# A change to a kernel

A Trainium2 kernel in raw Bass. Each change is traced through the code before it is run; then its result is given, and at the end why.

## The inputs

The reference program's inputs, by name, type and shape:

~~~text
L0_attn_x: float32 [8, 512, 512]
L0_attn_qkv_w: float32 [1536, 512]
L0_attn_qkv_norm_w: float32 [512]
L0_attn_proj_w: float32 [512, 512]
L0_attn_proj_norm_w: float32 [512]
L0_attn_norm_w: float32 [512]
L0_attn_s: float32 [16]
L0_ffn_W1: float32 [2048, 512]
L0_ffn_W2: float32 [512, 2048]
L0_ffn_W3: float32 [2048, 512]
~~~

## The kernel

This version passes the check below. Parts that the changes do not touch are left out, as marked.

~~~python
from contextlib import ExitStack
import numpy as np
import concourse.bass as bass
from concourse import mybir
ALU = mybir.AluOpType
ACT = mybir.ActivationFunctionType
AX = mybir.AxisListType
F32 = mybir.dt.float32
F16 = mybir.dt.float16
I32 = mybir.dt.int32
P = 128
EXPONENT = 0x7F800000
# ... lines 13 to 22 left out
def macaron_kernel(nc, x, qkv_w, qkv_norm_w, proj_w, proj_norm_w, norm_w, s, w1, w2, w3, out):
    B, T, D = x.shape
    H = w1.shape[0]
    HEADS = s.shape[0]
    HD = D // HEADS
    TT = T // P
    KT = D // P
    HT = H // P
# ... lines 31 to 36 left out
    FOURTHS = 4
    BUTTERFLIES = HT.bit_length() - 2
    CHUNKS = 4
    TERNS = 4
    FORKED = 4
    HALF_D, HALF_H, HALF_T = D // 2, H // 2, T // 2
# ... lines 43 to 45 left out
    with ctx:
        def sb(name, shape, dt=F32):
            return ctx.enter_context(nc.sbuf_tensor(name, shape, dt))
        def sem(name):
            return ctx.enter_context(nc.semaphore(name))
        w1t = sb("w1t", [P, 2, KT, H], F16)
        w3t = sb("w3t", [P, 2, KT, H], F16)
        w2t = sb("w2t", [P, HT, 2, D], F16)
# ... lines 54 to 63 left out
        tern = cent[:].rearrange("p b d -> p (b d)").bitcast(F16).rearrange("p (r d) -> p r d", d=D)
# ... lines 65 to 70 left out
        at, offsets, start = {}, {}, 0
# ... lines 72 to 91 left out
        x1_dram = nc.dram_tensor("x1_dram", [B, P, TT, D], F32, kind="Internal").ap()
        x2_dram = nc.dram_tensor("x2_dram", [B, P, TT, D], F32, kind="Internal").ap()
        hid_dram = nc.dram_tensor("hid_dram", [HT, P, 2, T], F16, kind="Internal").ap()
        unit_dram = nc.dram_tensor("unit_dram", [2 * B, 7, P, 2, D], F16, kind="Internal").ap()
# ... lines 96 to 102 stand in the diff
        spare = at["yt"][:, 3 * D:4 * D]
        SUMS, EARLY_SUMS = 2 * (HT // 2) * 2, 17
# ... lines 105 to 107 left out
        def sum_tile(i):
            home = sum_home(i)
            if i % 2 == 0:
                return [home[:, HALF_D * m:HALF_D * (m + 1)].rearrange("p (k d) -> p k d", k=2) for m in range(2)]
            return [home[:, 7 * HALF_D:8 * HALF_D].rearrange("p (k d) -> p k d", k=2), sum_extra[:]]
        def sum_parts(i):
            return sum_home(i)[:, D:D + 5 * P].bitcast(F16).rearrange("p (u a d) -> p u a d", u=5, a=2)
        def sum_turned(i):
            return sum_home(i)[:, D + 5 * P:D + 10 * P].bitcast(F16).rearrange("p (u a d) -> p u a d", u=5, a=2)
        def sum_piece(i):
            j, rest = divmod(i, 4)
            return (j,) + divmod(rest, 2)
# ... lines 120 to 124 left out
        wst = work[:, first:first + 16 * D].rearrange("p (r d) -> p r d", r=16)
# ... lines 126 to 137 left out
        w2_parts = [v.bitcast(F16).rearrange("p (j a d) -> p j a d", a=2, d=P)
# ... lines 139 to 154 left out
        half = table[:, 72:76]
        ffn_unscale = table[:, 76:77]
# ... lines 157 to 179 left out
        rows = small[:, 0:64].rearrange("p (i j m) -> p i j m", i=2, j=HT)
# ... lines 181 to 191 left out
        d_bank = [bank(f"d_bank{t}") for t in range(TT)]
        a_bank = [bank("a_bank0"), bank("a_bank1")]
        pair_bank = [a_bank, [g_bank, l_bank]]
        x_first = [sem(f"x_first{t}") for t in range(TT)]
        x_loaded, y_stored = sem("x_loaded"), sem("y_stored")
        g_ready, l_ready, d_ready = sem("g_ready"), sem("l_ready"), sem("d_ready")
# ... lines 198 to 210 left out
        x1_stored, x2_stored, x1_fetched = sem("x1_stored"), sem("x2_stored"), sem("x1_fetched")
        hid_stored = [sem("hid_stored0"), sem("hid_stored1")]
        landed = [sem(f"landed{j}") for j in range(HT)]
# ... lines 214 to 223 stand in the diff
        k_hi, k_lo, k_turned, kd_f32, kd_hi, kd_lo = sem("k_hi"), sem("k_lo"), sem("k_turned"), sem("kd_f32"), sem("kd_hi"), sem("kd_lo")
# ... lines 225 to 227 left out
        rows_loaded, x_next_loaded = sem("rows_loaded"), sem("x_next_loaded")
# ... lines 229 to 235 stand in the diff
        w_hi, w_lo = sem("w_hi"), sem("w_lo")
# ... lines 237 to 245 stand in the diff
        decay_top, decay_fit = sem("decay_top"), sem("decay_fit")
        ORDER = [("ffn1", 0), ("ffn1", 1), ("ffn1", 2), ("ffn1", 3), ("ffn2", 0), ("ffn1", 4), ("ffn2", 1), ("ffn2", 2),
                 ("ffn1", 5), ("ffn2", 3), ("ffn1", 6), ("ffn2", 4), ("ffn1", 7), ("ffn2", 5), ("ffn2", 6), ("ffn2", 7)]
        PER = 3 * HT
        def add(slots, at, steps):
            slots.setdefault(at, []).extend(steps)
        def feed_forward(n, slots):
            base = PER * (n - 2)
            which, batch = ORDER[n]
            finish = [("resid", t) for t in range(TT)]
            steps = [("begin", n)]
            for j in range(HT):
# ... lines 258 to 265 left out
                steps += slots.get(base + 3 * j + 2, [])
            return steps
# ... lines 268 to 273 stand in the diff
            return 7 * (2 * chunk + mat) + PRODUCTS.index(name) + 1
        def region_at(chunk, region):
            return 4 * chunk + REGIONS.index(region) + 1
        def forked_feed_forward(n, slots):
            base = PER * (n - 2)
            steps = []
# ... lines 280 to 292 stand in the diff
                        own += [("operand", (n + 1, name))]
# ... lines 294 to 313 stand in the diff
        def norm_steps(key):
# ... lines 315 to 318 left out
        def attention_slots():
            slots, taken = {}, {}
# ... lines 321 to 325 left out
            for b in range(B):
# ... lines 327 to 351 left out
                norm(end + 11 + TT, ("ffn2", b))
            add(slots, 3, [("early", 3)])
            for at, b in ((39, 3), (109, 4), (253, 5), (343, 6), (461, 7)):
# ... lines 355 to 361 stand in the diff
            return slots
        FIRST_NORM, PERIOD, GROUP_PERIOD, LAST_SHIFT = -13, 78, 12, 4
        SUM_SLOT, LATER_SUM_SLOT = -14, 49
        SCALED = [slice(0, 1), slice(1, 2)] + [slice(j, j + 2) for j in range(2, HT, 2)]
        def scaled(j):
            return 1 + next(n for n, js in enumerate(SCALED) if j < js.stop)
        def first_steps(slots):
            key = ("ffn1", 0)
# ... lines 370 to 375 left out
            for i, part in enumerate(norm_steps(("ffn1", 1))):
# ... lines 377 to 408 left out
            for i, part in enumerate(norm_steps(("ffn1", 2))):
# ... lines 410 to 441 left out
        USES, COPIED, NORM, LN_NORM, FETCHED, fills, copies, written = {}, {}, {}, {}, {}, [0, 0], [0, 0], 0
        PLAIN, UNIT, UNITS_DONE, PLAIN_DONE = {}, {}, {}, {}
        for step, arg in STEPS:
            COPIED[step, arg] = tuple(copies)
            use = bank_use(step, arg)
# ... lines 447 to 461 left out
            elif step == "begin":
                current = ORDER[arg][0]
# ... lines 464 to 470 stand in the diff
            return COPIED[step, arg][b]
# ... lines 472 to 483 left out
        def splits(chunk, region):
            c = chunk % CHUNKS
            if c == 0 and region < 2:
                return [(slice(HALF_T * q, HALF_T * (q + 1)), q) for q in range(2)]
            return [(slice(0, T), 2 * c + (HT // 2 if region > 1 else 0))]
# ... lines 489 to 495 stand in the diff
            return first_hid[j] if n == 0 else hid[:, j % 2]
        block = ctx.enter_context(nc.Block())
        @block.sync
        def _(sp):
# ... lines 500 to 502 left out
            def quarter(q):
                src = qkv_w[q * D:(q + 1) * D, :] if q < 3 else proj_w
                return src.rearrange("(c p) d -> p c d", p=P)
            def load_quarter(q):
                for half in range(2):
                    rows_h = slice(2 * half, 2 * half + 2)
                    if q:
                        sp.wait_ge(q_sum, 2 * q - 1 + half)
                    sp.dma_start(qst[:, rows_h, :], quarter(q)[:, rows_h, :]).then_inc(qst_loaded[half], 16)
            def load_w2(t, half):
                cols = slice(half * H // 2, (half + 1) * H // 2)
                sp.dma_start(w2n[:, t, cols], w2[P * t:P * (t + 1), cols]).then_inc(w2_loaded[t], 16)
            for t in range(TT):
                sp.dma_start(xin[:, t, :], x[0, P * t:P * (t + 1), :]).then_inc(x_first[t], 16)
            for j in range(1, STAGES):
                load_chunk(j)
# ... lines 519 to 526 stand in the diff
                    n = f.n
                elif step == "wprep":
                    c, m = divmod(arg, 2)
                    sp.wait_ge(w_lo, arg + 1)
                    sp.dma_start_transpose((w1t, w3t)[m][:, :, :, P * c:P * (c + 1)].rearrange("p a k h -> p (a k) h"),
                                           w_parts[arg % 4].rearrange("p a d -> p (a d)")).then_inc(w_turned[arg % 4], 16)
# ... lines 533 to 541 left out
                elif step == "next_q":
                    sp.wait_ge(ln_norm, TT * (NORM["ffn1", 1] + 1))
                    load_quarter(0)
                elif step == "next_x":
                    sp.wait_ge(q_sum, 2 * FOURTHS)
                    sp.dma_start(x_next, x[arg].rearrange("(t p) d -> p t d", p=P)).then_inc(x_next_loaded, 16)
                elif step == "qsum" and arg[1] and arg[0] < FOURTHS - 1:
                    load_quarter(arg[0] + 1)
                elif step == "w2split":
# ... lines 551 to 567 stand in the diff
                elif step == "reload":
# ... lines 569 to 579 left out
                    sp.dma_start(second_hid[j], hid_dram[j]).then_inc(landed[j], 16)
                elif step == "resid" and f.which == "ffn1":
                    if arg == TT - 1:
                        sp.wait_ge(res_done, TT * (n + 1))
                        sp.dma_start(x1_dram[f.batch], x1).then_inc(x1_stored, 16)
# ... lines 585 to 631 stand in the diff
                    if nf > FORKED:
                        sp.wait_ge(p_done, product_at(chunk_of(nf, 0) - 1, 1, name))
                    elif u < 4:
                        sp.wait_ge(l_ready, HT * (nf - 1))
                        sp.wait_ge(sum_stored, 16 * SUMS)
                    else:
                        sp.wait_ge(l_ready, HT * nf)
                    for b in range(2):
                        sp.wait_ge(u_stored[b], 16 * 4 * (UNIT[ORDER[nf]] + 1))
                    unit = {1: 0, 5: 3, 6: 6, 2: 1, 7: 5, 3: 2, 4: 4}[name]
                    sp.dma_start_transpose(operand[u].rearrange("p (e t) -> p e t", t=P),
                                           unit_dram[nf, unit].rearrange("p i e -> p (i e)")).then_inc(operand_landed[u], 16)
                elif step in ("umix", "ulow"):
                    key, i = arg
                    nf, first_round = ORDER.index(key), 0 if step == "umix" else 2
                    for b in range(2):
                        sp.wait_ge(u_lo, 8 * UNIT[key] + 4 * i + first_round + b + 1)
                        parts = halves[:, b].rearrange("p a d -> p (a d)")
                        if step == "umix" and b == 1:
                            sp.dma_start(unit_dram[nf, 2, :, i, :], parts[:, 0:D]).then_inc(u_stored[b], 16)
                        else:
                            units = slice(0, 2) if step == "umix" else slice(3 + 2 * b, 5 + 2 * b)
                            sp.dma_start(unit_dram[nf, units, :, i, :].rearrange("u p e -> p u e"),
                                         parts.rearrange("p (u e) -> p u e", u=2)).then_inc(u_stored[b], 16)
                    if step == "ulow" and i == 1 and key[0] == "ffn1" and key[1] < B - 1:
# ... lines 657 to 673 stand in the diff
                    if i:
# ... lines 675 to 691 stand in the diff
                    for t in (TT - 2, TT - 1):
                        b, _ = filled("proj", (arg, t))
                        sp.wait_ge(a_free[b], copied("proj", (arg, t), b) + 1)
                    sp.dma_start(x2_dram[arg], x2).then_inc(x2_stored, 16)
# ... lines 696 to 720 left out
                elif step == "split":
# ... lines 722 to 725 left out
                    if key[0] == "ffn1":
                        target = operand_of(ORDER.index(key))
                        if key[1] == 3:
                            sp.wait_ge(sum_stored, 16 * EARLY_SUMS)
                    sp.dma_start_transpose(target[:, :, :, P * t:P * (t + 1)].rearrange("p a k t -> p (a k) t"), turned
# ... lines 731 to 739 stand in the diff
            def link(ins):
# ... lines 741 to 746 left out
            nc.gpsimd.memset(half[:], -0.5).then_inc(pool_const, 1)
# ... lines 748 to 753 stand in the diff
                    pool.wait_ge(ln_veps, m + 1)
                    if m:
                        pool.wait_ge(ln_norm, TT * m)
                    nc.gpsimd.tensor_tensor(rstd[:], veps[:], half[:], ALU.pow).then_inc(ln_rstd, 1)
# ... lines 758 to 766 left out
                elif step == "fly":
                    t, st = arg
                    src, dst = (w2n[:, t, :], w2f[t]) if st % 2 == 0 else (w2f[t], w2n[:, t, :])
                    if st == 0:
# ... lines 771 to 773 left out
                        else:
                            pool.wait_ge(l_ready, HT)
# ... lines 776 to 781 left out
                    if st < BUTTERFLIES - 1:
# ... lines 783 to 788 stand in the diff
                elif step == "decay":
                    pool.wait_ge(w_ss, 2 * HT)
                    pool.wait_ge(w2_ss, 4 * KT)
# ... lines 792 to 801 left out
        def _(act):
# ... lines 803 to 811 left out
            def hid_free(chunk):
                if chunk:
                    act.wait_ge(part_ready, TT * chunk)
                else:
                    act.wait_ge(d_ready, TT * FORKED)
                    act.wait_ge(lo_ready, HT * FORKED)
            for step, arg in STEPS:
# ... lines 819 to 825 left out
                elif step == "w2sum":
                    t, part = divmod(arg, 2)
# ... lines 828 to 830 left out
                elif step == "wprep":
                    j, m = divmod(arg, 2)
                    act.wait_ge(w_sc, scaled(j))
                    if arg >= 4:
                        act.wait_ge(w_turned[arg % 4], 16 * (arg // 4))
                    nc.scalar.activation(w_parts[arg % 4][:, 0, :], stage[:, j % STAGES, m, :], ACT.Copy,
                                         scale=row_sc[:, j, m:m + 1]).then_inc(w_hi, 1)
                elif step == "w2split":
# ... lines 839 to 841 left out
                    if arg < 2:
                        act.wait_ge(w_turned[2 + arg], 16 * 2 * HT // 4)
# ... lines 844 to 850 stand in the diff
                    act.wait_ge(w2_had, arg + 1)
                    for half, j in enumerate((arg, arg + HT // 2)):
                        nc.scalar.activation(w2t[:, j, 0, :], pair_bank[arg % 2][half][:], ACT.Copy, scale=f2[:, j:j + 1]
                                             ).then_inc(w2_final_hi, 1)
                elif step == "decay":
                    act.wait_ge(decay_rates, 3)
                    act.wait_ge(ln_norm, TT * (NORM["ffn1", 2] + 1))
# ... lines 858 to 868 left out
                    nc.scalar.activation(mask[:], mask[:], ACT.Copy, scale=decay_bound[:]).then_inc(decay_fit, 1)
# ... lines 870 to 876 stand in the diff
                    j = arg
                    if n == 0:
                        act.wait_ge(w_sc, scaled(j))
                    act.wait_ge(g_ready, n * HT + (j + 1))
# ... lines 881 to 941 left out
                elif step == "product":
                    chunk, mat, name = arg
                    if name == 1:
                        act.wait_ge(p_done, product_at(chunk, mat, 1))
                        if mat:
                            act.wait_ge(s_gate, region_at(chunk, 2))
                        elif chunk:
                            act.wait_ge(s_hid, region_at(chunk - 1, 2))
                        else:
                            act.wait_ge(res_done, TT * FORKED)
                        for cols, j in splits(chunk, 0):
                            ins = nc.scalar.activation(d_bank[0][:, cols], g_bank[:, cols], ACT.Copy, scale=ratio[:, j, mat:mat + 1])
# ... lines 954 to 967 stand in the diff
                                act.wait_ge(summed, 2 * chunk + 1)
                            else:
                                act.wait_ge(p_done, product_at(chunk, 0, name))
                            if chunk:
                                act.wait_ge(s_lo, region_at(chunk - 1, region))
                            else:
                                act.wait_ge(l_ready, HT * FORKED)
# ... lines 975 to 1040 left out
        def _(dve):
# ... lines 1042 to 1072 left out
            for step, arg in STEPS:
# ... lines 1074 to 1175 left out
                elif step == "product":
                    chunk, mat, name = arg
                    group = 2 * chunk + mat
# ... lines 1179 to 1192 left out
                    if mat == 1:
                        for what, region in {2: (("linear", 0),), 3: (("linear", 3), ("low", 0), ("linear", 1)),
# ... lines 1195 to 1200 left out
                            else:
                                dve.wait_ge(p_done, product_at(chunk, 1, name))
                            dve.wait_ge(s_gate, region_at(chunk, region))
                            for cols, j in splits(chunk, region):
                                scale = l_rest[:, j:j + 1] if region else l_first[:, j:j + 1]
                                ins = nc.vector.scalar_tensor_tensor(out=gate_s[region][:, cols], in0=source(1, region)[:, cols], scalar=scale,
                                                                     in1=gate_s[region][:, cols], op0=ALU.mult, op1=ALU.mult)
                            ins.then_inc(s_hid, 1)
# ... lines 1209 to 1223 stand in the diff
                    nc.vector.tensor_scalar(s_row[:], s_row[:], -1.0, None, ALU.mult).then_inc(decay_rates, 1)
# ... lines 1225 to 1255 left out
                elif step == "qprep":
                    r = arg
                    if r == 0:
# ... lines 1259 to 1265 stand in the diff
                    nc.vector.scalar_tensor_tensor(out=signs, in0=wst[:, r, :], scalar=0.5, in1=negative, op0=ALU.is_gt,
                                                   op1=ALU.subtract).then_inc(q_tern, 1)
                elif step == "qsum":
                    q, part = arg
                    dve.wait_ge(qst_loaded[part], 16 * (q + 1))
# ... lines 1271 to 1371 left out
                elif step == "prep":
                    key, t = arg
                    m = NORM[key]
                    src = norm_source(key)[:, t, :]
# ... lines 1376 to 1382 stand in the diff
                        dve.wait_ge(u_lo, 8 * UNITS_DONE[key])
# ... lines 1384 to 1396 left out
                elif step == "turn":
                    t = arg[1]
                    b, fill = filled(step, arg)
                    dst = xt[:, :, :, P * t:P * (t + 1)]
# ... lines 1401 to 1512 left out
        def _(pe):
# ... lines 1514 to 1520 left out
            for step, arg in STEPS:
# ... lines 1522 to 1530 left out
                elif step == "w2pair":
                    i, banks = arg, pair_bank[arg % 2]
# ... lines 1533 to 1539 stand in the diff
                    else:
# ... lines 1541 to 1547 left out
                elif step in ("gate", "lin"):
                    j = arg
                    src = f.x
                    wt, dst, done = (w1t, g_bank, g_ready) if step == "gate" else (w3t, l_bank, l_ready)
# ... lines 1552 to 1557 left out
                                pe.wait_ge(flipped[t % 2], flips(("ffn1", f.batch), t))
# ... lines 1559 to 1588 left out
                elif step == "product":
                    chunk, mat, name = arg
                    c, u = chunk % CHUNKS, PRODUCTS.index(name)
                    w = (w1t, w3t)[mat]
                    if c == 0 and mat == 0:
# ... lines 1594 to 1601 stand in the diff
                        elif chunk:
                            pe.wait_ge(s_hid, region_at(chunk - 1, 0))
                        else:
                            pe.wait_ge(gate_ready, HT * FORKED)
# ... lines 1606 to 1616 left out
                    dst = {1: g_bank, 2: g_bank, 5: l_bank, 6: d_bank[0], 7: d_bank[0], 4: d_bank[0], 3: d_bank[1]}[name]
                    x_unit = operand[u].rearrange("p (i a k t) -> p i a k t", i=2, a=2, k=2)
                    for q in range(2):
                        j = 2 * c + q
                        for k in range(2):
                            for wp, xp in ((0, 0), (0, 1), (1, 0)):
# ... lines 1623 to 1626 left out
                                ins = nc.tensor.matmul(dst[:, HALF_T * q:HALF_T * (q + 1)].rearrange("p (i t) -> p i t", i=2), weights,
                                                       x_unit[:, :, xp, k, :], start=(name in (1, 5) and q == 0 and k == 0 and wp == xp),
# ... lines 1629 to 1638 stand in the diff
                        pe.wait_ge(res_done, TT * FORKED)
                    half, off = t // 2, P * (t % 2)
                    for m in range(2):
# ... lines 1642 to 1648 stand in the diff
                    key, t = arg
                    b = take(step, arg)
# ... lines 1651 to 1662 left out
                elif step in ("q", "k"):
                    a, g = arg
                    b = take(step, arg)
                    if step == "q" and g == 0:
                        for t in (2, 3):
# ... lines 1668 to 1674 stand in the diff
                            ins = nc.tensor.matmul(a_bank[b][:], wqkv[:, k, col:col + P], zt[:, part, k, :],
                                                   start=(k == 0 and part == 0), stop=(k == KT - 1 and part == 1))
# ... lines 1677 to 1699 left out
                elif step == "pv":
# ... lines 1701 to 1713 left out
                    for h in range(HG):
                        col = P * c + HD * h
# ... lines 1716 to 1746 left out
~~~

## The check

Each version is built for the chip and then run in the instruction-level simulator with its race detector on. The run must end, and the outputs must be finite and agree with the reference within bounds. A version can fail by a data race, a semaphore race, a deadlock, NaN or inf, wrong values, a read of memory that it has not written, or a refusal by the build. The simulator fills memory that was never written with NaN and refuses most reads of bytes that still belong to an earlier tile. The race detector takes semaphore waits and drains, with what follows from them, as order. Queue order serves between TensorE's matmuls and transposes, except in the row-tile case below; on another engine it does not order a compute instruction's write after an earlier compute instruction's read, whatever the distance. It also counts as data races, when nothing orders them, two engines on one PSUM bank and 32-partition quadrant, reads included; two matmuls from different row tiles of one tiling mode into one bank and quadrant; and two Pool instructions in which different Q7 cores both read or both write the same 16 partitions, the cores being counted from each operand's start partition. A wait on an engine's compute instruction covers its earlier compute instructions. Most reads of SBUF or PSUM bytes last written under another tensor's name are refused, padding included.

## Change 1, to the kernel above

~~~diff
--- before.py
+++ after.py
@@ -96,7 +96,8 @@
         sum_dram = nc.dram_tensor("sum_dram", [2, CHUNKS, 5, P, 2, 2, 2, P], F16, kind="Internal").ap()
         gate_s = [w3t[:, 0, i, HALF_H:H].bitcast(F32) for i in range(4)]
         res_rows = w3t[:, 1, :, HALF_H:H].bitcast(F32)
-        ring = [w1t[:, i // 4, i % 4, HALF_H:H] for i in range(8)]
+        RING = 7
+        ring = [w1t[:, i // 4, i % 4, HALF_H:H] for i in range(RING)]
         hid_s = work[:, offsets["hid"]:offsets["hid"] + 4 * D].bitcast(F16).rearrange("p (r a t) -> p r a t", r=4, a=2)
         operand = ([xt_whole[:].bitcast(F16)[:, 2 * D * u:2 * D * (u + 1)] for u in range(4)]
                    + [at["yt"].bitcast(F16)[:, 2 * D * u:2 * D * (u + 1)] for u in range(3)])
@@ -214,10 +215,12 @@
         x1_back = [sem(f"x1_back{t}") for t in range(TT)]
         u_hi, u_lo, u_mixed = sem("u_hi"), sem("u_lo"), sem("u_mixed")
         u_stored = [sem("u_stored0"), sem("u_stored1")]
-        ring_landed, operand_landed = landed[0:8], landed[8:15]
+        operand_landed = landed[0:7]
+        ring_landed = [sem(f"ring_landed{i}") for i in range(RING)]
+        res_landed = [sem("res_landed0"), sem("res_landed1")]
         p_done, forked, shared, summed = sem("p_done"), sem("forked"), sem("shared"), sem("summed")
         s_gate, s_hid, s_hi, s_lo = sem("s_gate"), sem("s_hid"), sem("s_hi"), sem("s_lo")
-        part_ready, part_added, res_loaded = sem("part_ready"), sem("part_added"), sem("res_loaded")
+        part_ready, part_added = sem("part_ready"), sem("part_added")
         sum_loaded = [sem("sum_loaded0"), sem("sum_loaded1")]
         sum_hi, sum_lo, sum_mixed = sem("sum_hi"), sem("sum_lo"), sem("sum_mixed")
         sum_flipped, sum_stored, sums_fit = sem("sum_flipped"), sem("sum_stored"), sem("sums_fit")
@@ -229,7 +232,6 @@
         w_loaded = [sem(f"w_loaded{b}") for b in range(STAGES)]
         w2_loaded = [sem(f"w2_loaded{t}") for t in range(KT)]
         qst_loaded = [sem("qst_loaded0"), sem("qst_loaded1")]
-        wst_loaded = [sem(f"wst_loaded{q}") for q in range(FOURTHS)]
         pool_const, dve_const, act_const = sem("pool_const"), sem("dve_const"), sem("act_const")
         pool_chain, dve_chain = sem("pool_chain"), sem("dve_chain")
         w_ss, w_sc = sem("w_ss"), sem("w_sc")
@@ -237,9 +239,8 @@
         w_turned = [sem(f"w_turned{b}") for b in range(4)]
         w2_ss, w2_but, w2_f = sem("w2_ss"), sem("w2_but"), sem("w2_f")
         w2_tops, w2_tops_turned, w2_top, w2_all = sem("w2_tops"), sem("w2_tops_turned"), sem("w2_top"), sem("w2_all")
-        w2_hi, w2_lo, w2_turned = sem("w2_hi"), sem("w2_lo"), [sem(f"w2_turned{b}") for b in range(4)]
+        w2_hi, w2_lo = sem("w2_hi"), sem("w2_lo")
         w2_had, w2_final_hi, w2_final_lo = sem("w2_had"), sem("w2_final_hi"), sem("w2_final_lo")
-        q_turned = [sem(f"q_turned{b}") for b in range(TERNS)]
         q_sum, q_all, q_scales, q_scaled, q_tern = (sem("q_sum"), sem("q_all"), sem("q_scales"), sem("q_scaled"),
                                                     sem("q_tern"))
         decay_numbers, decay_rates, decay_exp = sem("decay_numbers"), sem("decay_rates"), sem("decay_exp")
@@ -268,6 +269,9 @@
         PRODUCTS = (1, 5, 6, 2, 7, 3, 4)
         SUMMED = (5, 6, 7, 3, 4)
         REGIONS = (0, 3, 1, 2)
+        PART_TILES = (2, 3, 0, 1)
+        def x1_stores(b):
+            return 16 * (b + 1 + max(0, b + 1 - FORKED))
         def chunk_of(n, c):
             return CHUNKS * (n - FORKED) + c
         def product_at(chunk, mat, name):
@@ -280,13 +284,13 @@
             if n == FORKED:
                 for i, name in enumerate(PRODUCTS):
                     steps += [("operand", (n, name)), ("ring", i)]
-                steps += [("ring", 7), ("rows", n)]
+                steps += [("rows", (n, 0)), ("rows", (n, 1))]
             for c in range(CHUNKS):
                 chunk, at = chunk_of(n, c), base + PER // CHUNKS * c
                 def product(mat, name):
                     own = [("product", (chunk, mat, name))]
                     if name in SUMMED:
-                        later = 5 * (2 * chunk + mat) + SUMMED.index(name) + 8
+                        later = 5 * (2 * chunk + mat) + SUMMED.index(name) + RING
                         if later < 10 * CHUNKS * (2 * B - FORKED):
                             own += [("ring", later)]
                     if mat == 1 and c == CHUNKS - 1 and n < 2 * B - 1:
@@ -294,20 +298,20 @@
                     return own
                 def slot(i):
                     return slots.get(at + i, [])
-                steps += product(0, 1) + slot(0) + product(0, 5)
-                if n == FORKED and c == 0:
-                    steps += [("begin", n - 1), ("down", HT - 1)] + [("resid", t) for t in range(TT)]
-                steps += product(0, 6) + product(0, 2) + slot(1) + product(0, 7) + product(0, 3) + slot(2) + product(0, 4) + slot(3)
-                for t in range(TT):
-                    if chunk:
-                        steps += [("part", (chunk - 1, t))]
-                    steps += slot(4 + t)
-                steps += product(1, 1) + slot(8) + product(1, 5) + product(1, 6) + product(1, 2) + slot(9)
-                if c == 0 and n > FORKED:
-                    steps += [("rows", n)]
-                steps += product(1, 7) + product(1, 3) + slot(10) + product(1, 4) + [("lows", chunk)] + slot(11)
+                for mat in range(2):
+                    def part(i):
+                        return [("part", (chunk - 1, 2 * mat + i))] if chunk else []
+                    steps += product(mat, 1) + product(mat, 5)
+                    if n == FORKED and c == mat == 0:
+                        steps += [("begin", n - 1), ("down", HT - 1)] + [("resid", t) for t in range(TT)]
+                    steps += slot(6 * mat) + slot(6 * mat + 1) + part(0) + slot(6 * mat + 2)
+                    steps += product(mat, 6) + product(mat, 2) + slot(6 * mat + 3) + part(1) + slot(6 * mat + 4)
+                    steps += product(mat, 7) + product(mat, 3)
+                    if c == 0 and n > FORKED:
+                        steps += [("rows", (n, mat))]
+                    steps += product(mat, 4) + ([("lows", chunk)] if mat else []) + slot(6 * mat + 5)
             if n == 2 * B - 1:
-                steps += [("part", (chunk, t)) for t in range(TT)]
+                steps += [("part", (chunk, i)) for i in range(TT)]
             return steps
         def unit_norm(key):
             return key[0] in ("ffn1", "ffn2") and ORDER.index(key) >= FORKED
@@ -355,7 +359,7 @@
                 norm(at, ("ffn1", b))
             for i in range(SUMS):
                 at = SUM_SLOT + 3 * i if i < EARLY_SUMS else LATER_SUM_SLOT + 3 * (i - EARLY_SUMS)
-                add(slots, at - 1, [("sload", i)])
+                add(slots, at - 4 if i not in (0, EARLY_SUMS) else at - 1, [("sload", i)])
                 add(slots, at, [("smix", i)])
                 add(slots, at + 1, [("ssplit", i)])
                 add(slots, at + 3, [("sstore", i)])
@@ -464,7 +468,7 @@
             elif step == "resid" and arg == TT - 1 and current == "ffn1":
                 written += 1
             elif step == "fetch":
-                FETCHED[arg] = max(written, arg + 1)
+                FETCHED[arg] = max(16 * written, x1_stores(arg))
         def filled(step, arg):
             return USES[step, arg]
         def copied(step, arg, b):
@@ -489,7 +493,7 @@
         def second_rows(key):
             return flow if key == ("ffn2", 0) else spare
         def fifth(mat):
-            return hid_s[:, 3].rearrange("p a t -> p (a t)").bitcast(F32) if mat else gate_s[3]
+            return w1t[:, 1, 3, HALF_H:H].bitcast(F32) if mat else gate_s[3]
         def source(mat, region):
             return fifth(mat) if region == 3 else [g_bank, d_bank[1], d_bank[0]][region][:]
         def hidden(n, j):
@@ -519,8 +523,6 @@
             sp.dma_start(x_next, x[1].rearrange("(t p) d -> p t d", p=P)).then_inc(x_next_loaded, 16)
             x_tiles = x.rearrange("b (t p) d -> (b t) p d", p=P)
             out_tiles = out.rearrange("b (t p) d -> (b t) p d", p=P)
-            w_sums = [mat.rearrange("(m j p) (k h d) -> j h m p k d", m=2, p=P, k=2, d=P) for mat in (w1, w3)]
-            row_sets = {"ffn1": x.rearrange("b (t p) d -> b p t d", p=P), "ffn2": x2_dram}
             for step, arg in STEPS:
                 if step == "begin":
                     f = FeedForward(arg)
@@ -551,17 +553,17 @@
                     t, q = divmod(arg, CHUNKS)
                     sp.wait_ge(w2_lo, arg + 1)
                     sp.dma_start_transpose(w2t[:, CHUNKS * q:CHUNKS * (q + 1), :, P * t:P * (t + 1)].rearrange("p j a d -> p (j a) d"),
-                                           w2_parts[arg % 4].rearrange("p j a d -> p (j a d)")).then_inc(w2_turned[arg % 4], 16)
+                                           w2_parts[arg % 4].rearrange("p j a d -> p (j a d)")).then_inc(w_turned[arg % 4], 16)
                     if arg == KT * CHUNKS - 1:
                         for w in range(FOURTHS):
-                            sp.dma_start(wst[:, 4 * w:4 * w + 4, :], quarter(w)).then_inc(wst_loaded[w], 16)
+                            sp.dma_start(wst[:, 4 * w:4 * w + 4, :], quarter(w)).then_inc(x_first[w], 16)
                 elif step == "qprep":
                     r = arg
                     sp.wait_ge(q_tern, r + 1)
                     if r == 0:
                         sp.wait_ge(d_step, 8)
                     dst, col = (wqkv, r) if r < QKV_T else (wproj, r - QKV_T)
-                    sp.dma_start_transpose(dst[:, :, P * col:P * (col + 1)], tern[:, r % TERNS, :]).then_inc(q_turned[r % TERNS], 16)
+                    sp.dma_start_transpose(dst[:, :, P * col:P * (col + 1)], tern[:, r % TERNS, :]).then_inc(w_turned[r % TERNS], 16)
                 elif step == "low" and n == 1:
                     sp.wait_ge(lo_ready, HT + arg + 1)
                     sp.dma_start(hid_dram[arg], spill[arg % 2]).then_inc(hid_stored[arg % 2], 16)
@@ -585,47 +587,21 @@
                         if f.batch < B - 1:
                             sp.dma_start(xin[:], x_tiles[bass.ds((f.batch + 1) * TT, TT)].rearrange("t p d -> p t d")
                                          ).then_inc(x_loaded, 16)
-                elif step == "part":
-                    chunk, t = arg
-                    if chunk % CHUNKS < CHUNKS - 1:
-                        continue
+                elif step == "part" and arg[0] % CHUNKS == CHUNKS - 1 and arg[1] % 2 and ORDER[FORKED + arg[0] // CHUNKS][1] < B - 1:
+                    chunk, i = arg
                     which, batch = ORDER[FORKED + chunk // CHUNKS]
-                    if which == "ffn2" and batch == B - 1:
-                        sp.wait_ge(part_added, TT * chunk + t + 1)
-                        sp.dma_start(out_tiles[batch * TT + t], res_rows[:, t, :]).then_inc(y_stored, 16)
-                    elif t == TT - 1 and which == "ffn2":
-                        sp.wait_ge(part_added, TT * (chunk + 1))
-                        sp.dma_start(out_tiles[bass.ds(batch * TT, TT)].rearrange("t p d -> p t d"), res_rows).then_inc(y_stored, 16)
-                    elif t == TT - 1 and batch < B - 1:
-                        sp.wait_ge(part_added, TT * (chunk + 1))
-                        sp.dma_start(x1_dram[batch], res_rows).then_inc(x1_stored, 16)
-                elif step == "rows":
-                    nf = arg
-                    which, batch = ORDER[nf - 1]
-                    if nf == FORKED:
-                        sp.wait_ge(l_ready, HT * nf)
-                    elif which == "ffn2":
-                        sp.wait_ge(y_stored, 16 * (batch + 1))
-                    elif batch < B - 1:
-                        sp.wait_ge(x1_stored, 16 * (batch + 1))
-                    else:
-                        sp.wait_ge(part_added, TT * chunk_of(nf, 0))
-                    which, batch = ORDER[nf]
-                    if which == "ffn2":
-                        sp.wait_ge(x2_stored, 16 * (batch + 1))
-                    sp.dma_start(res_rows, row_sets[which][batch]).then_inc(res_loaded, 16)
-                elif step == "ring":
-                    group, i = divmod(arg, 5)
-                    chunk, mat = divmod(group, 2)
-                    if arg < 8:
-                        sp.wait_ge(g_ready, HT * FORKED)
-                        sp.wait_ge(sum_stored, 16 * SUMS)
-                    else:
-                        used, k = divmod(arg - 8, 5)
-                        sp.wait_ge(p_done, product_at(used // 2, used % 2, SUMMED[k]))
-                    unit = {5: 3, 6: 0, 7: 2, 3: 1, 4: 4}[SUMMED[i]]
-                    sp.dma_start(ring[arg % 8], sum_dram[mat, chunk % CHUNKS, unit].rearrange("p q k a h -> p (q k a h)")
-                                 ).then_inc(ring_landed[arg % 8], 16)
+                    pair = slice(PART_TILES[i - 1], PART_TILES[i] + 1)
+                    if batch < B - 1:
+                        sp.wait_ge(part_added, TT * chunk + i + 1)
+                        if which == "ffn2":
+                            sp.dma_start(out_tiles[bass.ds(batch * TT + pair.start, 2)].rearrange("t p d -> p t d"),
+                                                res_rows[:, pair, :]).then_inc(y_stored, 16)
+                        else:
+                            sp.dma_start(x1_dram[batch, :, pair, :], res_rows[:, pair, :]).then_inc(x1_stored, 16)
+                elif step == "part" and arg[0] == CHUNKS * (2 * B - FORKED) - 1:
+                    i, t = arg[1], PART_TILES[arg[1]]
+                    sp.wait_ge(part_added, TT * arg[0] + i + 1)
+                    sp.dma_start(out_tiles[(B - 1) * TT + t], res_rows[:, t, :]).then_inc(y_stored, 16)
                 elif step == "operand":
                     nf, name = arg
                     u = PRODUCTS.index(name)
@@ -657,17 +633,6 @@
                         sp.wait_ge(ln_norm, TT * (NORM[key] + 1))
                         sp.dma_start(xin[:], x_tiles[bass.ds((key[1] + 1) * TT, TT)].rearrange("t p d -> p t d")
                                      ).then_inc(x_loaded, 16)
-                elif step == "sload":
-                    i = arg
-                    j, m, h = sum_piece(i)
-                    if i == 0:
-                        sp.wait_ge(q_tern, 16)
-                    elif i == EARLY_SUMS:
-                        sp.wait_ge(l_ready, HT * 3)
-                    if i >= 2:
-                        sp.wait_ge(sum_lo, 3 * (i - 1))
-                    for half, tile in enumerate(sum_tile(i)):
-                        sp.dma_start(tile, w_sums[m][j, h, half]).then_inc(sum_loaded[i % 2], 16)
                 elif step == "ssplit":
                     i = arg
                     sp.wait_ge(sum_lo, 3 * (i + 1))
@@ -675,17 +640,11 @@
                         sp.wait_ge(sum_stored, 16 * i)
                     sp.dma_start_transpose(sum_turned(i).rearrange("p u a d -> p (u a) d"),
                                            sum_parts(i).rearrange("p u a d -> p (u a d)")).then_inc(sum_flipped, 16)
-                elif step == "sstore":
-                    i = arg
-                    j, m, h = sum_piece(i)
-                    sp.wait_ge(sum_flipped, 16 * (i + 1))
-                    sp.dma_start(sum_dram[m, j // 2, :, :, j % 2, h].rearrange("u p a d -> p u (a d)"),
-                                 sum_turned(i).rearrange("p u a d -> p u (a d)")).then_inc(sum_stored, 16)
                 elif step == "early":
                     sp.wait_ge(x1_stored, 16 * 2)
                     sp.dma_start(x1, x[arg].rearrange("(t p) d -> p t d", p=P)).then_inc(x_next_loaded, 16)
                 elif step == "fetch":
-                    sp.wait_ge(x1_stored, 16 * FETCHED[arg])
+                    sp.wait_ge(x1_stored, FETCHED[arg])
                     sp.wait_ge(ln_norm, TT * (NORM[("ffn1", 3) if arg == 1 else ("qkv", arg - 1)] + 1))
                     sp.dma_start(x1, x1_dram[arg]).then_inc(x1_fetched, 16)
                 elif step == "keep":
@@ -731,9 +690,9 @@
                                            ).then_inc(flipped[t % 2], 16)
                     if key[0] == "o" and key[1] < B - 1:
                         if t == 0:
-                            sp.wait_ge(x1_stored, 16 * (key[1] + 1))
+                            sp.wait_ge(x1_stored, x1_stores(key[1]))
                         sp.dma_start(x2[:, t, :], x1_dram[key[1], :, t, :]).then_inc(x1_back[t], 16)
-            sp.wait_ge(y_stored, 16 * (B - 1 + TT))
+            sp.wait_ge(y_stored, 16 * (2 * (B - 1) + TT))
         @block.gpsimd
         def _(pool):
             chain = [0]
@@ -748,6 +707,8 @@
             nc.gpsimd.iota(junk[:, 2 * P:3 * P].bitcast(I32), [[0, P]], base=0, channel_multiplier=1).then_inc(pool_const, 1)
             nc.gpsimd.iota(junk[:, 3 * P:4 * P].bitcast(I32), [[1, P]], base=0, channel_multiplier=0).then_inc(pool_const, 1)
             pool.wait_ge(pool_const, 4)
+            w_sums = [mat.rearrange("(m j p) (k h d) -> j h m p k d", m=2, p=P, k=2, d=P) for mat in (w1, w3)]
+            row_sets = {"ffn1": x.rearrange("b (t p) d -> b p t d", p=P), "ffn2": x2_dram}
             for step, arg in STEPS:
                 if step == "stat":
                     m = NORM[arg]
@@ -783,6 +744,51 @@
                         link(ins)
                     else:
                         ins.then_inc(w2_but, 1)
+                elif step == "rows":
+                    nf, side = arg
+                    which, batch = ORDER[nf - 1]
+                    if nf == FORKED:
+                        pool.wait_ge(l_ready, HT * nf)
+                    elif which == "ffn2":
+                        pool.wait_ge(y_stored, 16 * (2 * batch + side + 1))
+                    elif batch < B - 1:
+                        pool.wait_ge(x1_stored, x1_stores(batch) - 16 * (1 - side))
+                    else:
+                        pool.wait_ge(part_added, TT * (chunk_of(nf, 0) - 1) + 2 * (side + 1))
+                    which, batch = ORDER[nf]
+                    if which == "ffn2":
+                        pool.wait_ge(x2_stored, 16 * (batch + 1))
+                    pair = slice(PART_TILES[2 * side], PART_TILES[2 * side] + 2)
+                    nc.gpsimd.dma_start(res_rows[:, pair, :], row_sets[which][batch][:, pair, :]).then_inc(res_landed[side], 16)
+                elif step == "ring":
+                    group, i = divmod(arg, 5)
+                    chunk, mat = divmod(group, 2)
+                    if arg < RING:
+                        pool.wait_ge(g_ready, HT * FORKED)
+                        pool.wait_ge(sum_stored, 16 * SUMS)
+                    else:
+                        used, k = divmod(arg - RING, 5)
+                        pool.wait_ge(p_done, product_at(used // 2, used % 2, SUMMED[k]))
+                    unit = {5: 3, 6: 0, 7: 2, 3: 1, 4: 4}[SUMMED[i]]
+                    nc.gpsimd.dma_start(ring[arg % RING], sum_dram[mat, chunk % CHUNKS, unit].rearrange("p q k a h -> p (q k a h)")
+                                 ).then_inc(ring_landed[arg % RING], 16)
+                elif step == "sload":
+                    i = arg
+                    j, m, h = sum_piece(i)
+                    if i == 0:
+                        pool.wait_ge(q_tern, 16)
+                    elif i == EARLY_SUMS:
+                        pool.wait_ge(l_ready, HT * 3)
+                    if i >= 2:
+                        pool.wait_ge(sum_lo, 3 * (i - 1))
+                    for side, tile in enumerate(sum_tile(i)):
+                        nc.gpsimd.dma_start(tile, w_sums[m][j, h, side]).then_inc(sum_loaded[i % 2], 16)
+                elif step == "sstore":
+                    i = arg
+                    j, m, h = sum_piece(i)
+                    pool.wait_ge(sum_flipped, 16 * (i + 1))
+                    nc.gpsimd.dma_start(sum_dram[m, j // 2, :, :, j % 2, h].rearrange("u p a d -> p u (a d)"),
+                                 sum_turned(i).rearrange("p u a d -> p u (a d)")).then_inc(sum_stored, 16)
                 elif step == "qmean":
                     pool.wait_ge(q_sum, 2 * FOURTHS)
                     nc.gpsimd.partition_all_reduce(asum_all, asum, P, bass.bass_isa.ReduceOp.add).then_inc(q_all, 1)
@@ -844,7 +850,7 @@
                     elif arg < 4:
                         act.wait_ge(flipped[arg - 2], flips(("ffn1", 1), arg))
                     else:
-                        act.wait_ge(w2_turned[arg % 4], 16 * (arg // 4))
+                        act.wait_ge(w_turned[arg % 4], 16 * 8 + 16 * (arg // 4))
                     nc.scalar.activation(w2_parts[arg % 4][:, :, 0, :], w2f[t][:, D * q:D * (q + 1)].rearrange("p (j d) -> p j d", d=P), ACT.Copy,
                                          scale=w2_scale[:]).then_inc(w2_hi, 1)
                 elif step == "w2pair":
@@ -870,7 +876,7 @@
                 elif step == "qscale":
                     act.wait_ge(q_scales, 1)
                     for r in (2 * arg, 2 * arg + 1):
-                        act.wait_ge(wst_loaded[r // 4], 16)
+                        act.wait_ge(x_first[r // 4], 32)
                         part = 6 if r < QKV_T else 7
                         nc.scalar.activation(wst[:, r, :], wst[:, r, :], ACT.Copy, scale=tiny[:, part:part + 1]).then_inc(q_scaled, 1)
                 elif step == "gate":
@@ -954,14 +960,14 @@
                         ins.then_inc(forked, 1)
                     elif name == 5:
                         act.wait_ge(p_done, product_at(chunk, mat, 5))
-                        if mat:
-                            hid_free(chunk)
+                        if chunk and mat:
+                            act.wait_ge(s_hid, region_at(chunk - 1, 3))
                         elif chunk:
                             act.wait_ge(s_lo, region_at(chunk - 1, 3))
                         else:
                             act.wait_ge(l_ready, HT * FORKED)
                         nc.scalar.copy(fifth(mat), l_bank[:]).then_inc(forked, 1)
-                    regions = {2: (0,), 3: (3, 1), 4: (2,)}.get(name, ())
+                    regions = ({2: (0,), 3: (3, 1), 4: (2,)}, {3: (0, 3, 1), 4: (2,)})[mat].get(name, ())
                     for region in regions:
                         if mat == 0:
                             if region == 3:
@@ -1209,15 +1215,16 @@
                 elif step == "lows":
                     forked_low(arg, 2)
                 elif step == "part":
-                    chunk, t = arg
-                    dve.wait_ge(part_ready, TT * chunk + t + 1)
-                    if chunk % CHUNKS == 0 and t == 0:
-                        dve.wait_ge(res_loaded, 16 * (chunk // CHUNKS + 1))
+                    chunk, i = arg
+                    t = PART_TILES[i]
+                    dve.wait_ge(part_ready, TT * chunk + i + 1)
+                    if chunk % CHUNKS == 0 and i % 2 == 0:
+                        dve.wait_ge(res_landed[i // 2], 16 * (chunk // CHUNKS + 1))
                     last_first = ORDER[FORKED + chunk // CHUNKS] == ("ffn1", B - 1) and chunk % CHUNKS == CHUNKS - 1
                     dst = x1 if last_first else res_rows
                     if chunk % CHUNKS:
-                        dve.wait_ge(part_added, TT * (chunk - 1) + t + 1)
-                    nc.vector.scalar_tensor_tensor(out=dst[:, t, :], in0=d_bank[2 + t % 2][:], scalar=ffn_unscale[:],
+                        dve.wait_ge(part_added, TT * (chunk - 1) + i + 1)
+                    nc.vector.scalar_tensor_tensor(out=dst[:, t, :], in0=d_bank[2 + i % 2][:], scalar=ffn_unscale[:],
                                                    in1=res_rows[:, t, :], op0=ALU.mult, op1=ALU.add).then_inc(part_added, 1)
                 elif step == "decay":
                     dve.wait_ge(rows_loaded, 16 * 4)
@@ -1259,7 +1266,7 @@
                         for t in (2, 3):
                             dve.wait_ge(flipped[t % 2], flips(("ffn1", 2), t))
                     elif r >= TERNS:
-                        dve.wait_ge(q_turned[r % TERNS], 16 * (r // TERNS))
+                        dve.wait_ge(w_turned[r % TERNS], 16 * 12 + 16 * (r // TERNS))
                     dve.wait_ge(q_scaled, r + 1)
                     signs, negative = tern[:, r % TERNS, :], tern[:, TERNS + r % 2, :]
                     link(nc.vector.tensor_scalar(negative, wst[:, r, :], -0.5, None, ALU.is_lt))
@@ -1376,7 +1383,7 @@
                     dve.wait_ge(ln_rstd, m + 1)
                     if (key, t) == (("qkv", 0), 0):
                         for r in range(TERNS):
-                            dve.wait_ge(q_turned[r], 16 * 16 // TERNS)
+                            dve.wait_ge(w_turned[r], 16 * 12 + 16 * 16 // TERNS)
                     if t and m:
                         dve.wait_ge(ln_lo, TT * PLAIN[key] + t)
                     elif UNITS_DONE[key]:
@@ -1533,7 +1540,7 @@
                     if i == 0:
                         pe.wait_ge(dve_const, 2)
                         for b in range(4):
-                            pe.wait_ge(w2_turned[b], 16 * KT * CHUNKS // 4)
+                            pe.wait_ge(w_turned[b], 16 * 8 + 16 * KT * CHUNKS // 4)
                     elif i == 1:
                         pe.wait_ge(gate_ready, 2 * HT)
                         pe.wait_ge(hfull_ready, 2 * HT)
@@ -1594,8 +1601,8 @@
                         pe.wait_ge(operand_landed[u], 16 * (chunk // CHUNKS + 2))
                     if name in SUMMED:
                         i = 5 * (2 * chunk + mat) + SUMMED.index(name)
-                        pe.wait_ge(ring_landed[i % 8], 16 * (i // 8 + 2))
-                        unit = ring[i % 8].rearrange("p (q k a h) -> p q k a h", q=2, k=2, a=2)
+                        pe.wait_ge(ring_landed[i % RING], 16 * (i // RING + 1))
+                        unit = ring[i % RING].rearrange("p (q k a h) -> p q k a h", q=2, k=2, a=2)
                     if name == 1:
                         if mat:
                             pe.wait_ge(s_gate, region_at(chunk, 0))
@@ -1629,10 +1636,10 @@
                                                        stop=(k == 1 and wp == 1), skip_group_check=True)
                     ins.then_inc(p_done, 1)
                 elif step == "part":
-                    chunk, t = arg
-                    c, use = chunk % CHUNKS, TT * chunk + t
-                    if t == 0:
-                        pe.wait_ge(s_lo, 4 * (chunk + 1))
+                    chunk, i = arg
+                    c, use, t = chunk % CHUNKS, TT * chunk + i, PART_TILES[i]
+                    if i % 2 == 0:
+                        pe.wait_ge(s_lo, 4 * chunk + (4 if i else 3))
                     if use >= 2:
                         pe.wait_ge(part_added, use - 1)
                     else:
@@ -1642,7 +1649,7 @@
                         for q in range(2):
                             j, cols = HT // 2 * m + 2 * c + q, slice(HALF_T * q + off, HALF_T * q + off + P)
                             for hp, wp in ((0, 0), (0, 1), (1, 0)):
-                                ins = nc.tensor.matmul(d_bank[2 + t % 2][:], hid_s[:, 2 * m + half, hp, cols], w2t[:, j, wp, :],
+                                ins = nc.tensor.matmul(d_bank[2 + i % 2][:], hid_s[:, 2 * m + half, hp, cols], w2t[:, j, wp, :],
                                                        start=(m == 0 and q == 0 and hp == wp), stop=(m == 1 and q == 1 and hp == 1))
                     ins.then_inc(part_ready, 1)
                 elif step == "turn":
@@ -1668,7 +1675,7 @@
                             pe.wait_ge(flipped[t % 2], flips(("qkv", a), t))
                         if a == 0:
                             for r in range(TERNS):
-                                pe.wait_ge(q_turned[r], 16 * 16 // TERNS)
+                                pe.wait_ge(w_turned[r], 16 * 12 + 16 * 16 // TERNS)
                     col = "qk".index(step) * D + P * g
                     for k in range(KT):
                         for part in range(2):
~~~

### Trace

1. The diff, in order.
- `ring` shrinks from 8 slots to `RING = 7`. The freed `w1t[:, 1, 3, HALF_H:H]` becomes `fifth(1)`, formerly `hid_s[:, 3]`.
- `operand_landed` becomes `landed[0:7]`. `ring_landed` (7) and `res_landed` (2) are new; `res_loaded`, `wst_loaded`, `w2_turned` and `q_turned` go, their counts moving to `x_first` and `w_turned`.
- `PART_TILES = (2, 3, 0, 1)` and `x1_stores` are new. `rows` is split into two sides, and parts are interleaved with products.
- `sload` comes earlier. `rows`, `ring`, `sload` and `sstore` move from the SP queue to gpsimd.
- Forked stores of `res_rows` go out as pairs, two increments on `x1_stored` or `y_stored` per batch.
- ACT drops `hid_free` at name 5 and moves region 0 to name 3 for mat 1. PE and DVE `part` use the new order and waits.

2. Merged `w_turned` counts. There are 16 chunks, so `wprep` has 32 steps, 8 per slot, value 128. `w2split` has 16, 4 per slot, reaching 192; `qprep` has 16, reaching 256. The waits agree: `w2split` arg 4 waits 128+16 = 144, arg 15 waits 176, `w2pair` 0 waits 192, `qprep` r = 4 waits 208, and the q steps wait 256. Could a later family fill an earlier wait? The butterflies wait `l_ready, HT`, after every chunk of the first feed-forward. The q transposes wait `d_step, 8`, and a down product needs finished `w2t`, which `w2pair` writes. The PE waits on the first chunks are in left-out lines; nothing printed contradicts the order.

3. `x_first[w]` gets 16 at the start and 16 from `wst`; `act.wait_ge(x_first[r // 4], 32)` asks for both. The second load follows `w2_lo` of the last split, long after the first norm. The counts fit.

4. `operand_landed[u]` still waits `16 * (chunk // CHUNKS + 2)`: one `reload` increment, then one per forked pass, the same for `landed[0:7]` as for 8..14. `ring_landed` is fresh, so `i // RING + 1` is right: use 0 waits 16, use 7 waits 32. Load 7 waits on the product of use 0. Each slot has one load in flight.

5. `fifth(1)`: ACT writes it at chunk 0 after `l_ready, HT * FORKED`, when the older reads of that half of `w1t` are over; no ring slot covers it now. For chunk 1 and later it waits `s_hid, region_at(chunk - 1, 3)`, incremented after DVE reads `source(1, 3)`. The reuse is ordered.

6. Does dropping `hid_free` from name 5 expose `hid_s`? Its definition stays and region 0 moves after both late parts, but the region writes are in left-out lines, so no finding rests on them.

7. Part order: i = 0, 1 use tiles 2, 3, so `half = 1`, which read `hid_s` rows 1 and 3. `REGIONS = (0, 3, 1, 2)` means those lows exist at `s_lo` 4*chunk+3; rows 0 and 2 need 4, and i = 2 waits that. Bank `2 + i % 2` is reused after `part_added` of use - 2. Chunk-to-chunk `part_added, TT * (chunk - 1) + i + 1` names the same tile.

8. `sload` i now sits at the slot just before `smix` i-1. It waits `sum_lo, 3 * (i - 1)`, produced by `ssplit` i-2, one slot earlier still, so Pool does not block on later work. The tile columns and the parts/turned columns of one home are disjoint (0:512 or 1792:2048 against 512:1792 at D = 512), so an outstanding `sstore` is not overwritten. The totals on `sum_loaded` are two loads per use, as earlier.

9. `x1_stores`: batches 0 to 3 give 16, 32, 48, 64; batch 4 gives 16*(5+1) = 96, that is 64 plus two pairs. `fetch` and the `o` step wait for the whole batch. The final `y_stored` is 16*(14+4) = 288 with seven batches of two stores and four single ones. The totals agree.

10. Does anything wait for only one of a pair? Yes, Pool's `rows`:
`pool.wait_ge(x1_stored, x1_stores(batch) - 16 * (1 - side))` and
`pool.wait_ge(y_stored, 16 * (2 * batch + side + 1))`.
For nf = 5, batch 0, side 0 waits `y_stored >= 16`. SP issues tiles 2, 3 after `part_added >= TT*chunk + 2` (+16, to 16), then tiles 0, 1 after `TT*chunk + 4` (+16, to 32). For nf = 6 the same occurs with `x1_stored`: side 0 waits 80 while the second pair takes it from 80 to 96.

11. Is the second store held back until the first has landed, or until Pool has passed its wait? For nf = 6, SP between the two has only `part_added`. PE's part 2 waits `s_lo` and `part_added`; DVE's part 2 of the old pass waits `part_ready` and earlier `part_added`. `res_landed[0]` is awaited only at chunk 0 of the new pass, whose parts come one chunk later. Ring loads queued behind `rows` on Pool could hold PE: the load issued right after `("rows", (n, 0))` is `SUMMED` index 4 + 7 = 11, product (chunk+1, 0, 6), later than the old pass's parts 2 and 3. Loads for earlier products were already queued ahead of `rows`. So neither path orders the second store after Pool's wait.

12. Consequence: two stores can be in flight on one semaphore. The Trainium skill's DMA page says a DMA's 16 increments come from engines finishing independently, that completion is not FIFO per issuing engine, and that two DMAs in flight sharing one semaphore let an intermediate wait pass before the first has landed. Value 16 may be eight from each store. Then `nc.gpsimd.dma_start(res_rows[:, pair, :], ...)` may overwrite tiles 2, 3 still being read. The loads got separate `res_landed` semaphores; the stores did not.

13. The ffn1 batch 7 case waits on `part_added`, incremented by one engine, with TT*(chunk-1)+2 and +4; that one is sound. Side 1 waits ask for the total and are sound as well.

14. The counts, buffers and part order close on the printed lines, apart from the unseen `hid_s` region writes. The side 0 waits on `y_stored` and `x1_stored` do not: increments of two unordered DMAs can meet them. In time the stores lie several products apart, so values would likely stay right; the detector is the likely first to object, as a semaphore race, with the dependent overwrite of `res_rows` as the second possibility.

Verdict before the run: it fails with a semaphore race (chance of passing: 27 in 100).

### Result

The version failed with a semaphore race.

~~~text
SemaphoreRace: SP (I-873) increments semaphore 136:x1_stored from 80 to 96 and is not ordered after Pool (I-2270)'s wait for it >= 80, which can be met by SP (I-871) (incremented it to 80) and also by this update: on hardware the wait may pass after either.
~~~

## Trying a fix

Steps 10 to 12 found this: SP I-873 is batch 4's second pair, 80 to 96; Pool I-2270 is side 0's wait, 96 - 16 = 80. SP must see the first pair landed before issuing the second; y_stored needs the same wait, at 16 * (2 * batch + 1).

~~~diff
--- before.py
+++ after.py
@@ -594,4 +594,9 @@
                     if batch < B - 1:
                         sp.wait_ge(part_added, TT * chunk + i + 1)
+                        if i == TT - 1:
+                            if which == "ffn2":
+                                sp.wait_ge(y_stored, 16 * (2 * batch + 1))
+                            else:
+                                sp.wait_ge(x1_stored, x1_stores(batch) - 16)
                         if which == "ffn2":
                             sp.dma_start(out_tiles[bass.ds(batch * TT + pair.start, 2)].rearrange("t p d -> p t d"),
~~~

The second pair's increments now follow every increment that the side 0 wait counts, so they cannot stand in for the first pair. Both totals stay unchanged. SP waits only for its own earlier store, which adds no cycle. The main risk is a second fault hidden by the first, most likely in the moved hid_s region writes or in another moved queue's ordering. Chance of passing: 76 in 100.

The patched version deadlocked.

~~~text
DeadlockException: Deadlock detected!
simulate(): machine quiescent with 50 timeline(s) still parked — deadlock:
  core 0 I-13176: parked on SemWait { wait: SyncWait { sync_type: semaphore, id: 184, ant_name: Some("part_added"), wait_mode: sem_ge_imm, wait_value: Some(144), wait_reg: None }, receive_overhead_ns: 7 }
  core 0 I-13177: parked on DeviceAcquire { device: Engine { engine: DVE, component: WAIT_STAGE }, role: OTHER, parts: DeviceParts { mask: 65535, mode: 0 } }
  core 0 I-13178: parked on DeviceAcquire { device: Engine { engine: DVE, component: WAIT_STAGE }, role: OTHER, parts: DeviceParts { mask: 65535, mode: 0 } }
  core 0 I-13179: parked on DeviceAcquire { device: Engine { engine: DVE, component: WAIT_STAGE }, role: OTHER, parts: DeviceParts { mask: 65535, mode: 0 } }
[cut]
~~~

### A second try, on top of the first

The semaphore race is gone; a second fault that it hid now shows. I-13176 waits for part_added >= 144, and the next three listed queue at DVE's wait stage, likely behind it. Only DVE's parts raise part_added; 144 = 4 * 36 needs ("part", (35, 3)). No printed DVE part waits 144, since chunk 36 skips that wait, so the waiter is likely ("qkv", 7)'s norm, reading x1. Before the change part 3 preceded slot(7); now it follows slot(9). A step in slots 7 to 9 thus waits for a later DVE instruction. Only here does x1 come straight from parts. The repair restores part 2 before slot(6) and part 3 before slot(7) in that one chunk, keeping the interleaving elsewhere.

~~~diff
--- before.py
+++ after.py
@@ -305,6 +305,10 @@
                     if n == FORKED and c == mat == 0:
                         steps += [("begin", n - 1), ("down", HT - 1)] + [("resid", t) for t in range(TT)]
-                    steps += slot(6 * mat) + slot(6 * mat + 1) + part(0) + slot(6 * mat + 2)
-                    steps += product(mat, 6) + product(mat, 2) + slot(6 * mat + 3) + part(1) + slot(6 * mat + 4)
+                    if mat == 1 and c == 0 and ORDER[n - 1] == ("ffn1", B - 1):
+                        steps += part(0) + slot(6) + part(1) + slot(7) + slot(8)
+                        steps += product(mat, 6) + product(mat, 2) + slot(9) + slot(10)
+                    else:
+                        steps += slot(6 * mat) + slot(6 * mat + 1) + part(0) + slot(6 * mat + 2)
+                        steps += product(mat, 6) + product(mat, 2) + slot(6 * mat + 3) + part(1) + slot(6 * mat + 4)
                     steps += product(mat, 7) + product(mat, 3)
                     if c == 0 and n > FORKED:
~~~

Parts 2 and 3 of chunk 35 regain their original places relative to the slots, so part_added can reach 144 before the slot step that asks for it. They use d_bank[2] and d_bank[3], apart from the products' banks, and every count is unchanged. A step in left-out lines, or a race that the deadlock kept from being reported, remains the risk. Chance of passing: 77 in 100.

The patched version passed the check.

The pass confirms that both edits together satisfy the check; neither the `y_stored` wait nor the part move was tested alone, and no version ran on a chip. The patch cures the race and gives up overlap between a batch's two paired stores, and in one chunk the new part placement. The first try says "SP must see the first pair landed"; a semaphore per pair would also serve. The second guesses at left-out lines in naming the norm as the waiter. Two printed waits that it does not weigh also ask `part_added` for 144: Pool's `rows` step (13, 1) and PE's part (36, 1). That I-13176 is DVE's is inferred from the three instructions numbered right after it, which are parked at DVE's wait stage.

## Why change 1 failed

An update that can also meet a wait must be ordered after that wait, or after the updates that the wait counts. The first half is the message's rule; the second is how a wait for at least a count works. In the kernel before the change one store covered all four tiles and the wait asked for the whole count.

The deadlock has its own rule: an engine runs its queue in order, so a wait on DVE for a count that DVE itself raises needs the raising instruction earlier in the step list. The kernel before the change had all four parts of the previous chunk ahead of `slot(7)`. That the waiting step is DVE's own and sits in slots 7 to 9 is inferred, since its code is left out, though the pass after the move fits it.

The DMA skill page says that two in-flight DMAs sharing a semaphore can pass an intermediate wait before the first has landed. A chip could then overwrite `res_rows` tiles 2 and 3 while they are still being stored; not run.

The trace in hindsight. The forecast was right about the first failure, and steps 10 to 12 decided it: the partial wait, the missing order and the shared count. Step 1 misplaces `res_loaded`, whose count goes to `res_landed`, not to `x_first` or `w_turned`.

The trace missed the second fault. Step 7 checked the part order against banks, `s_lo` and `part_added`, but not against the slot steps that the parts now follow, so step 14's claim that the part order closes was too wide.

Step 10 also gave the `y_stored` case at `nf` = 5 (16, then 32). The message names only `x1_stored`, so whether the checker would object to `y_stored` in a later pass as well is not run. The patched version orders the second store in both cases.

The pass of the patched version leaves no checker objection there to the doubts of steps 2 and 6, which rested on left-out lines, as did step 7's match of regions to `hid_s` rows.

To carry over. When one DMA store is split into two on the same semaphore and a consumer on another queue waits for only the first, check that something orders the second store after that wait or after the first store's completion; otherwise add such an order, or give each part its own semaphore. When steps are re-interleaved, check also that no engine now waits for a count that it raises itself only later in its queue.
